# A change to a kernel

A Trainium2 kernel in raw Bass for eight cores. Each change is traced through the code before it is run; then its result is given, and at the end why.

## The inputs

The reference program's inputs, by name, type and shape, before any split over the cores:

~~~text
x: float32 [8, 128, 256]
ctx_2048: float32 [8, 128, 256]
mask_BxS2_bk0: bool [8, 128]
g_xattn: float32 [2]
g_ffn: float32 [2]
L0_ffn_gate_w: float32 [256, 8]
L0_ffn_gate_b: float32 [8]
L0_ffn_w1: float32 [8, 256, 1024]
L0_ffn_b1: float32 [8, 1024]
L0_ffn_w2: float32 [8, 1024, 256]
L0_ffn_b2: float32 [8, 256]
L1_ffn_gate_w: float32 [64, 256]
L1_ffn_experts_w1: float32 [64, 176, 256]
L1_ffn_experts_w2: float32 [64, 256, 176]
L1_ffn_shared_gate_up: float32 [704, 256]
L1_ffn_shared_down: float32 [256, 352]
~~~

## The kernel

This version passes the check below. Parts that the changes do not touch are left out, as marked.

~~~python
import math
import concourse.bass as bass
from concourse import mybir
from contextlib import ExitStack
F32 = mybir.dt.float32
F32R = mybir.dt.float32r
U8 = mybir.dt.uint8
ALU = mybir.AluOpType
ACT = mybir.ActivationFunctionType
AX_X = mybir.AxisListType.X
CORES = 8
P = 128
B, S, D = 8, 128, 256
KD = D // P
E0, F0, TOP0 = 8, 1024, 2
E1, I1, TOP1, SH1 = 64, 176, 6, 352
EPS = 1e-5
NEG = -1e30
LEAST_MAX, LEAST_SUM = -1e29, 1e-30
UNIT = 512
CHUNKS = UNIT // P
PER_EXPERT0 = F0 // UNIT
FIRST1 = E0 * PER_EXPERT0
UNITS = FIRST1 + E1 * I1 // UNIT
UP, DOWN = KD * UNIT, CHUNKS * D
HALVES = slice(0, CHUNKS // 2), slice(CHUNKS // 2, CHUNKS)
REP = P // E1
SH_CHUNKS = -(-SH1 // P)
SH_PAD = SH_CHUNKS * P
SH_UP, SH_DOWN = KD * 2 * SH_PAD, SH_CHUNKS * D
PAIR_SLOTS, SPLIT_SLOTS, HID_SLOTS = 12, 6, 3
X_T, CTX_T, X, MASK = 0, D, 2 * D, 3 * D
GAINS = MASK + S // 4
CTX = GAINS + 4
GATE0 = CTX + D
GATE_B = GATE0 + KD * E0
B1 = GATE_B + E0
GATE1 = B1 + FIRST1 * CHUNKS
PACK = GATE1 + KD * E1
WARM_START, WARM_SCORE0, WARM_SOFTMAX0, WARM_NORM2 = 8, 2, 5, 2
ROUTE_STEP, TURN_STEP, B2_STEP = 1, 4, 6
CATCH_UP, LEAD = 7, 2
def split_by(v):
    if v >= FIRST1:
        return v + LEAD
    return max(1, v) if v <= CATCH_UP else v + 1
def split_in(v):
    return range(split_by(v), min(split_by(v + 1), FIRST1 if v < FIRST1 else UNITS))
def place(v):
    return v if v < FIRST1 else v + 1
SHARED_PLACE = FIRST1
def ups_through(v):
    return v + 1 if v < FIRST1 else v + 3
def flamingo_kernel(nc, pack, b2, w_first, w_pairs, w_last, w_sh_up, w_sh_down, out):
    with ExitStack() as stack:
        def sb(name, shape, dt=F32):
            return stack.enter_context(nc.sbuf_tensor(name, shape, dt))
        def sem(name):
            return stack.enter_context(nc.semaphore(name))
        packed = sb("packed", [P, PACK])
        x_in_t = packed[:, X_T:CTX_T].rearrange("p (k s) -> p k s", k=KD)
        ctx_t = packed[:, CTX_T:X].rearrange("p (k m) -> p k m", k=KD)
        mask_sb = packed[:, MASK:GAINS].bitcast(U8)
        ctx_tg = sb("ctx_tg", [P, KD, S])
        ctx_sb = packed[:, CTX:GATE0]
        gate_sb = [packed[:, GATE0:GATE_B].rearrange("p (k e) -> p k e", k=KD),
                   packed[:, GATE1:PACK].rearrange("p (k e) -> p k e", k=KD)]
        gate_b = packed[:, GATE_B:B1]
        gains = packed[:, GAINS:CTX]
        b2_sb = sb("b2_sb", [E0, D])
        xs = packed[:, X:MASK]
        xn = sb("xn", [P, D])
        xr_t = sb("xr_t", [P, KD, S])
        rstd_on_all = sb("rstd_on_all", [P, S])
# ... lines 75 to 79 left out
        ctx_c = sb("ctx_c", [P, D])
        ctx_low = sb("ctx_low", [P, 1])
        xc_t = sb("xc_t", [P, KD, S])
        xt = sb("xt", [P, KD, S])
        tanh_g = sb("tanh_g", [P, 4])
        ident = sb("ident", [P, P])
        mean_of = sb("mean_of", [P, P])
        minus_half = sb("minus_half", [P, 1])
        stats = sb("stats", [P, 9])
        mean_var = sb("mean_var", [P, 2])
        mean0 = sb("mean0", [P, 1])
        rstd = sb("rstd", [P, 1])
        masked = sb("masked", [P, S])
        zeros = nc.const_aps.tensor(0.0, (P, P), F32)
        probs = sb("probs", [P, S])
        probs_t = sb("probs_t", [P, S])
        score_scale = sb("score_scale", [P, 1])
        minus_scale = sb("minus_scale", [P, 1])
        row_max = sb("row_max", [P, 1])
        neg_max = sb("neg_max", [P, 1])
        row_sum = sb("row_sum", [P, 1])
        row_inv = sb("row_inv", [P, 1])
        row_gain = sb("row_gain", [P, 1])
        row_gate = sb("row_gate", [P, 1])
        minus_mean = sb("minus_mean", [P, 1])
        score1 = sb("score1", [P, KD, D])
        logits = sb("logits", [P, E0])
        shifted = sb("shifted", [P, E0])
# ... lines 108 to 125 left out
        def bank(name):
            return stack.enter_context(nc.psum_tensor(name, [P, 512], F32))
        ps_up = [bank(f"ps_up{i}") for i in range(3)]
        ps_o = [bank(f"ps_o{i}") for i in range(2)]
        ps_a, ps_b, ps_m = bank("ps_a"), bank("ps_b"), bank("ps_m")
        ps_turn = [ps_a, ps_b]
        first_in, second_in, third_in, gate1_in, b2_in, sh_up_in, sh_down_in, stored = (
            sem(n) for n in ("first_in", "second_in", "third_in", "gate1_in", "b2_in", "sh_up_in", "sh_down_in", "stored"))
        first_up_in = sem("first_up_in")
        pair_in = [sem(f"pair_in{s}") for s in range(PAIR_SLOTS)]
        const_ready, vec, gains_ready = (sem(n) for n in ("const_ready", "vec", "gains_ready"))
        mean_done, xc_ready, var_ready, rstd_ready, xt_ready, sums_ready = (
            sem(n) for n in ("mean_done", "xc_ready", "var_ready", "rstd_ready", "xt_ready", "sums_ready"))
        xn_ready = [sem(f"xn_ready{k}") for k in range(KD)]
        x_ready, x_turned, x_kept, mean_spread, rstd_spread = (
            sem(n) for n in ("x_ready", "x_turned", "x_kept", "mean_spread", "rstd_spread"))
        x_low_ready, gate_ready, act_scaled = (
            sem(n) for n in ("x_low_ready", "gate_ready", "act_scaled"))
        ctx_mean_done, ctx_low_ready, ctx_c_ready, read0_mean, normal_ready = (
            sem(n) for n in ("ctx_mean_done", "ctx_low_ready", "ctx_c_ready", "read0_mean", "normal_ready"))
        score0_done, max_ready, scales_ready, probs_ready, probs_turned, probs_t_ready, read0_done = (
            sem(n) for n in ("score0_done", "max_ready", "scales_ready", "probs_ready", "probs_turned", "probs_t_ready", "read0_done"))
        score1_done, score1_ready, read1_done = (sem(n) for n in ("score1_done", "score1_ready", "read1_done"))
        logits_done, shifted_ready, expo_ready = (sem(n) for n in ("logits_done", "shifted_ready", "expo_ready"))
        comb_ready, comb_turned, comb0_t_ready, comb1_t_ready, b2_done = (
# ... lines 151 to 155 left out
        def up_of(v):
            return weights_sb[:, (v - 1) % PAIR_SLOTS, 0:UP].rearrange("p (k f) -> p k f", k=KD)
        def down_of(v):
            return weights_sb[:, v % PAIR_SLOTS, UP:UP + DOWN]
        block = stack.enter_context(nc.Block())
        @block.sync
        def _(sp):
            def load_pair(v):
                if v >= PAIR_SLOTS - 1:
                    sp.wait_ge(up_done, ups_through(v - PAIR_SLOTS + 1))
                if v >= PAIR_SLOTS:
                    sp.wait_ge(w_lo, v - PAIR_SLOTS + 1)
                if v < UNITS - 1:
                    sp.dma_start(weights_sb[:, v % PAIR_SLOTS], w_pairs[v]).then_inc(pair_in[v % PAIR_SLOTS], 16)
                else:
                    sp.dma_start(down_of(v), w_last).then_inc(pair_in[v % PAIR_SLOTS], 16)
            sp.dma_start(packed[:, X_T:CTX_T], pack[:, X_T:CTX_T]).then_inc(first_in, 16)
            sp.dma_start(packed[:, CTX:GATE1], pack[:, CTX:GATE1]).then_inc(third_in, 16)
            sp.dma_start(up_of(0).rearrange("p k f -> p (k f)"), w_first).then_inc(first_up_in, 16)
            for v in range(FIRST1):
                load_pair(v)
            sp.dma_start(packed[:, GATE1:PACK], pack[:, GATE1:PACK]).then_inc(gate1_in, 16)
            sp.dma_start(sh_up_sb[:].rearrange("p k f -> p (k f)"), w_sh_up).then_inc(sh_up_in, 16)
            sp.dma_start(sh_down_sb[:], w_sh_down).then_inc(sh_down_in, 16)
            for v in range(FIRST1, UNITS):
                load_pair(v)
            sp.wait_ge(x_final, 1)
            sp.dma_start(out, xs).then_inc(stored, 16)
            sp.wait_ge(stored, 16)
        @block.gpsimd
        def _(pool):
            def root(n):
                pool.wait_ge(var_ready, n + 1)
                pool.tensor_tensor(rstd[:], mean_var[:, 1:2], minus_half[:], ALU.pow).then_inc(rstd_ready, 1)
            pool.memset(ident[:], 0.0).then_inc(const_ready, 1)
            pool.wait_ge(const_ready, 1)
            pool.affine_select(out=ident[:], in_=ident[:], compare_op=ALU.not_equal, fill=1.0, base=0,
                               pattern=[[-1, P]], channel_multiplier=1).then_inc(const_ready, 1)
            pool.memset(mean_of[:], 1.0 / D).then_inc(const_ready, 1)
            pool.memset(minus_half[:], -0.5).then_inc(const_ready, 1)
            pool.memset(base_e[:], math.e).then_inc(const_ready, 1)
            pool.wait_ge(const_ready, 5)
            root(0)
            pool.wait_ge(rstd_ready, 1)
            pool.tensor_scalar(minus_scale[:], rstd[:], -float(D) ** -0.5, None, ALU.mult).then_inc(scales_ready, 1)
            pool.tensor_scalar(score_scale[:], rstd[:], float(D) ** -0.5, None, ALU.mult).then_inc(scales_ready, 1)
            root(1)
            pool.wait_ge(shifted_ready, 1)
            pool.tensor_tensor(pext[0][:, 0:E0], base_e[:], shifted[:], ALU.pow).then_inc(expo_ready, 1)
            root(2)
            root(3)
        @block.tensor
        def _(pe):
            def keep_warm(times):
                for _ in range(times):
                    nc.tensor.matmul(ps_up[2][:, 0:P], zeros, zeros, start=True, stop=True)
            def spread_deviation(n):
                pe.wait_ge(rstd_ready, n + 1)
                nc.tensor.transpose(ps_b[:, 0:S], rstd[:].broadcast_to([P, P]), ident[:]).then_inc(rstd_spread, 1)
            def first_use(layer, k):
                pe.wait_ge(xt_ready, KD * layer + k + 1)
            def free_bank(task):
                if task - 3 == SHARED_PLACE + 1:
                    pe.wait_ge(scaled, 1)
                elif task >= 3:
                    pe.wait_ge(act_done, task - 2 if task - 3 <= SHARED_PLACE else task - 3)
                return ps_up[task % 3]
            def up(v):
                task = ups_through(v) - 1
                dst = free_bank(task)
                if v == 0:
                    pe.wait_ge(first_up_in, 16)
                else:
                    pe.wait_ge(pair_in[(v - 1) % PAIR_SLOTS], 16 * ((v - 1) // PAIR_SLOTS + 1))
                for c in range(CHUNKS):
                    for k in range(KD):
                        if v == 0 and c == 0:
                            pe.wait_ge(x_kept, k + 1)
                        if v == 1 and c == 0:
                            first_use(0, k)
                        m = nc.tensor.matmul(dst[:, c * S:(c + 1) * S], up_of(v)[:, k, c * P:(c + 1) * P],
                                             (xr_t if v == 0 else xt)[:, k, :], start=k == 0, stop=k == KD - 1)
                    if v == 0 and c == 1:
                        spread_deviation(1)
                m.then_inc(up_done, 1)
            def up_shared_part(part):
                pe.wait_ge(sh_up_in, 16)
                dst = free_bank(SHARED_PLACE + part)
                for c in range(SH_CHUNKS):
                    for k in range(KD):
                        first = part * SH_PAD + c * P
                        m = nc.tensor.matmul(dst[:, c * S:(c + 1) * S], sh_up_sb[:, k, first:first + P],
                                             xc_t[:, k, :], start=k == 0, stop=k == KD - 1)
                m.then_inc(up_done, 1)
            def down_together(at, v, dst, start, stop):
                pe.wait_ge(w_lo, v + 1)
                pe.wait_ge(hid_lo_done, at + 1)
# ... lines 253 to 261 left out
                m.then_inc(down_done, 1)
            def multiply_down(at, chunks, weights, dst, start, stop):
                pe.wait_ge(hid_lo_done, at + 1)
                for c in range(chunks):
                    hi, lo = hid_hi[:, at % HID_SLOTS, c, :], hid_lo[:, at % HID_SLOTS, c, :]
                    cols = slice(c * D, (c + 1) * D)
                    nc.tensor.matmul(dst[:].rearrange("p (h d) -> p h d", h=2), hi, weights[:, :, cols],
                                     start=start and c == 0, stop=False)
                    m = nc.tensor.matmul(dst[:, D:2 * D], lo, weights[:, 0, cols], start=False,
                                         stop=stop and c == chunks - 1)
                m.then_inc(down_done, 1)
            def down0(v):
                expert, part = divmod(v, PER_EXPERT0)
                if part == 0 and expert >= 2:
                    pe.wait_ge(added, expert - 1)
                down_together(v, v, ps_o[expert % 2][:, 0:D], part == 0, part == PER_EXPERT0 - 1)
            def down_shared():
                pe.wait_ge(sh_lo, 1)
                multiply_down(SHARED_PLACE, SH_CHUNKS, sh_split[:], ps_o[0], True, False)
            def down1(v):
                pe.wait_ge(w_lo, v + 1)
                multiply_down(place(v), CHUNKS, split[:, v % SPLIT_SLOTS], ps_o[0], False, v == UNITS - 2)
            def gather_turned(k):
                for h in range(KD):
                    m = nc.tensor.matmul(ps_up[0][:, h * S:(h + 1) * S], score1[:, k, h * P:(h + 1) * P],
                                         ctx_tg[:, k, :], start=False, stop=k == KD - 1 and h == KD - 1)
                return m
            def gate(layer):
                dst = (ps_m[:, 0:E0], ps_o[1][:, D:D + E1])[layer]
                for k in range(KD):
                    m = nc.tensor.matmul(dst, (xt, xc_t)[layer][:, k, :], gate_sb[layer][:, k, :], start=k == 0,
                                         stop=k == KD - 1)
                m.then_inc(logits_done, 1)
            keep_warm(WARM_START)
            pe.wait_ge(const_ready, 3)
            pe.wait_ge(first_in, 16)
            for k in range(KD):
                m = nc.tensor.matmul(ps_a[:, 0:S], mean_of[:], x_in_t[:, k, :], start=k == 0, stop=k == KD - 1)
            m.then_inc(mean_done, 1)
            keep_warm(WARM_SCORE0)
            pe.wait_ge(second_in, 16)
            pe.wait_ge(xc_ready, 1)
            for k in range(KD):
                m = nc.tensor.matmul(ps_o[0][:, 0:S], xc_t[:, k, :], ctx_t[:, k, :], start=k == 0, stop=k == KD - 1)
            m.then_inc(score0_done, 1)
            for k in range(KD):
                m = nc.tensor.matmul(ps_m[:, 0:1], ctx_t[:, k, :], mean_of[:, 0:1], start=k == 0, stop=k == KD - 1)
            m.then_inc(ctx_mean_done, 1)
            keep_warm(WARM_SOFTMAX0)
            pe.wait_ge(probs_ready, 1)
            nc.tensor.transpose(ps_b[:, 0:S], probs[:], ident[:]).then_inc(probs_turned, 1)
            pe.wait_ge(probs_t_ready, 1)
            pe.wait_ge(ctx_c_ready, 1)
            for k in range(KD):
                nc.tensor.matmul((ps_o[1], ps_a)[k][:, 0:P], probs_t[:], ctx_c[:, k * P:(k + 1) * P], start=True,
                                 stop=True).then_inc(read0_done, 1)
            nc.tensor.matmul(ps_m[:, 0:1], probs_t[:], ctx_low[:], start=True, stop=True).then_inc(read0_mean, 1)
            for k in range(KD):
                pe.wait_ge(x_ready, k + 1)
                nc.tensor.transpose(ps_up[k][:, 0:S], xn[:, k * P:(k + 1) * P], ident[:]).then_inc(x_turned, 1)
            up(0)
            up(1)
            gate(0)
            for v in range(2, FIRST1):
                up(v)
                if v == TURN_STEP:
                    pe.wait_ge(comb_ready, 1)
                    nc.tensor.transpose(ps_m[0:E0, 0:S], comb0[:], ident[:]).then_inc(comb_turned, 1)
                if v == B2_STEP:
                    pe.wait_ge(b2_in, 16)
                    pe.wait_ge(comb0_t_ready, 1)
                    nc.tensor.matmul(ps_a[:, 0:D], comb0_t[:], b2_sb[:], start=True, stop=True).then_inc(b2_done, 1)
                down0(v - 2)
            down0(FIRST1 - 2)
            down0(FIRST1 - 1)
            pe.wait_ge(added, E0)
            nc.tensor.matmul(ps_m[:, 0:D], ident[:], xs, start=True, stop=False)
            for h in range(KD):
                nc.tensor.matmul(ps_up[0][:, h * S:(h + 1) * S], xs[:, h * P:(h + 1) * P], ident[:], start=h == 0,
                                 stop=False)
            pe.wait_ge(var_ready, 3)
            nc.tensor.matmul(ps_o[0][:, 0:S], mean_var[:, 0:1].broadcast_to([P, P]), ident[:], start=True, stop=False)
            keep_warm(WARM_NORM2)
            for k in range(KD):
                pe.wait_ge(xn_ready[k], 1)
                nc.tensor.matmul(ps_turn[k][:, 0:D], xn[:, k * P:(k + 1) * P], ctx_sb, start=True, stop=True
                                 ).then_inc(score1_done, 1)
            pe.wait_ge(ctx_tg_ready, 1)
            pe.wait_ge(score1_ready, 1)
            gather_turned(0)
            for k in range(KD):
                pe.wait_ge(sums_ready, k + 1)
                m = nc.tensor.matmul(ps_o[0][:, 0:S], score_sum[:, k:k + 1].broadcast_to([P, P]),
                                     ctx_tg_mean[:, k, :], start=False, stop=k == KD - 1)
            m.then_inc(mean_spread, 1)
            pe.wait_ge(score1_ready, KD)
            gather_turned(1).then_inc(x_turned, 1)
            for k in range(KD):
                m = nc.tensor.matmul(ps_m[:, 0:D], ctx_tg[:, k, :], score1[:, k, :], start=False, stop=k == KD - 1)
            m.then_inc(read1_done, 1)
            pe.wait_ge(xc_ready, 2)
            pe.wait_ge(gate1_in, 16)
            gate(1)
            up_shared_part(0)
# ... lines 366 to 382 left out
        def _(act):
            def upper_weights(v):
                act.wait_ge(pair_in[v % PAIR_SLOTS], 16 * (v // PAIR_SLOTS + 1))
                if v >= SPLIT_SLOTS:
                    act.wait_ge(down_done, place(v - SPLIT_SLOTS) + 1)
                nc.scalar.activation(split[:, v % SPLIT_SLOTS, 0, :], down_of(v), ACT.Copy
                                     ).then_inc(w_hi, 1)
            def upper_shared():
                act.wait_ge(sh_down_in, 16)
                nc.scalar.activation(sh_split[:, 0, :], sh_down_sb[:], ACT.Copy).then_inc(sh_hi, 1)
            def upper_hidden(at, chunks):
                act.wait_ge(scaled, at - SHARED_PLACE + 1)
                act.wait_ge(down_done, at - HID_SLOTS + 1)
                nc.scalar.activation(hid_hi[:, at % HID_SLOTS, 0:chunks, :], hid[:, at % 2, 0:chunks, :], ACT.Copy
                                     ).then_inc(hid_hi_done, 1)
            def gelu(v):
                if v == 0:
                    act.wait_ge(normal_ready, 1)
                act.wait_ge(up_done, ups_through(v))
                if v >= 2:
                    act.wait_ge(hid_lo_done, v - 1)
                for c in range(CHUNKS):
                    col = B1 + v * CHUNKS + c
                    src = act_sb[:, 0, c, :] if v == 0 else ps_up[v % 3][:, c * S:(c + 1) * S]
                    m = nc.scalar.activation(hid[:, v % 2, c, :], src, ACT.Gelu_apprx_tanh, bias=packed[:, col:col + 1])
                m.then_inc(act_done, 1)
            def silu(at, task, chunks):
                act.wait_ge(up_done, task + 1)
                if at >= SHARED_PLACE + 2:
                    act.wait_ge(scaled, at - SHARED_PLACE - 1)
                src = ps_up[task % 3][:, 0:chunks * S]
                if at == SHARED_PLACE:
                    act.wait_ge(gate_ready, 1)
                    src = gate_half[:].rearrange("p c s -> p (c s)")
                nc.scalar.activation(act_sb[:, at % 2, 0:chunks, :].rearrange("p c s -> p (c s)"), src, ACT.Silu
                                     ).then_inc(act_done, 1)
            act.dma_start(packed[:, CTX_T:CTX], pack[:, CTX_T:CTX]).then_inc(second_in, 16)
            act.dma_start(b2_sb[:], b2).then_inc(b2_in, 16)
            nc.scalar.preload_act_table(ACT.Exp)
            act.wait_ge(second_in, 16)
            nc.scalar.activation(tanh_g[:], gains, ACT.Tanh).then_inc(gains_ready, 1)
            act.wait_ge(ctx_mean_done, 1)
            nc.scalar.activation(ctx_low[:], ps_m[:, 0:1], ACT.Copy, scale=-1.0).then_inc(ctx_low_ready, 1)
            act.wait_ge(max_ready, 1)
            act.wait_ge(scales_ready, 2)
            nc.scalar.activation(probs[:], masked[:], ACT.Exp, bias=neg_max[:], scale=score_scale[:]
                                 ).then_inc(probs_ready, 1)
            act.wait_ge(ctx_low_ready, 1)
            act.wait_ge(third_in, 16)
            nc.scalar.activation(ctx_c[:], ctx_sb, ACT.Identity, bias=ctx_low[:]).then_inc(ctx_c_ready, 1)
            act.wait_ge(probs_turned, 1)
            nc.scalar.activation(probs_t[:], ps_b[:, 0:S], ACT.Copy).then_inc(probs_t_ready, 1)
            nc.scalar.preload_act_table(ACT.Gelu_apprx_tanh)
            for k in range(KD):
                act.wait_ge(x_turned, k + 1)
                nc.scalar.activation(xr_t[:, k, :], ps_up[k][:, 0:S], ACT.Copy).then_inc(x_kept, 1)
            upper_weights(0)
            for v in range(FIRST1):
                gelu(v)
                if v == TURN_STEP:
                    act.wait_ge(comb_turned, 1)
                    nc.scalar.activation(comb0_t[:], ps_m[0:E0, 0:S], ACT.Copy).then_inc(comb0_t_ready, 1)
                for u in split_in(v):
                    upper_weights(u)
# ... lines 447 to 449 left out
            act.wait_ge(x_low_ready, 1)
            act.wait_ge(rstd_ready, 3)
            nc.scalar.activation(xn[:, P:D], x_low[:, P:D], ACT.Copy, scale=rstd[:]).then_inc(xn_ready[1], 1)
            for k in range(KD):
                act.wait_ge(score1_done, k + 1)
# ... lines 455 to 457 left out
            for u in range(FIRST1 + 1, FIRST1 + LEAD):
                upper_weights(u)
            act.wait_ge(var_ready, 4)
            nc.scalar.activation(xs, ps_m[:, 0:D], ACT.Copy).then_inc(x_saved, 1)
            act.wait_ge(shifted_ready, 2)
            nc.scalar.activation(pext[1][:, 0:E1], ps_o[1][:, D:D + E1], ACT.Exp, bias=neg_max[:], scale=rstd[:]
# ... lines 464 to 475 left out
            for half in HALVES:
                nc.scalar.activation(act_sb[:, at % 2, half, :], ps_up[(ups_through(UNITS - 1) - 1) % 3][:].rearrange(
                    "p (c s) -> p c s", c=CHUNKS)[:, half, :], ACT.Silu).then_inc(act_done, 1)
            act.wait_ge(down_done, at - HID_SLOTS + 1)
            for h, half in enumerate(HALVES):
# ... lines 481 to 484 left out
        def _(dve):
            count = [0]
            def link(ins):
                count[0] += 1
                ins.then_inc(vec, 1)
                dve.wait_ge(vec, count[0])
            def count_in(ins):
                count[0] += 1
                ins.then_inc(vec, 1)
            def statistics(x):
                link(nc.vector.bn_stats(stats[:, 0:6], x))
                nc.vector.bn_aggr(mean_var[:], stats[:]).then_inc(var_ready, 1)
            def lower_weights(v):
                dve.wait_ge(w_hi, v + 1)
                slot = v % SPLIT_SLOTS
                nc.vector.tensor_tensor(split[:, slot, 1, :], down_of(v),
                                        split[:, slot, 0, :].bitcast(F32), ALU.subtract).then_inc(w_lo, 1)
            def lower_shared():
                dve.wait_ge(sh_hi, 1)
                nc.vector.tensor_tensor(sh_split[:, 1, :], sh_down_sb[:], sh_split[:, 0, :].bitcast(F32),
                                        ALU.subtract).then_inc(sh_lo, 1)
            def lower_hidden(at, chunks):
                slot = at % HID_SLOTS
                nc.vector.tensor_tensor(hid_lo[:, slot, 0:chunks, :], hid[:, at % 2, 0:chunks, :],
                                        hid_hi[:, slot, 0:chunks, :].bitcast(F32), ALU.subtract
                                        ).then_inc(hid_lo_done, 1)
            def split_hidden0(v):
                dve.wait_ge(act_done, v + 1)
                if v >= HID_SLOTS:
                    dve.wait_ge(down_done, v - HID_SLOTS + 1)
                link(nc.vector.tensor_copy(hid_hi[:, v % HID_SLOTS], hid[:, v % 2]))
                lower_hidden(v, CHUNKS)
            def shift0():
                dve.wait_ge(logits_done, 1)
                link(nc.vector.tensor_tensor(logits[:], ps_m[:, 0:E0], gate_b, ALU.add))
                link(nc.vector.tensor_reduce(row_max[:], logits[:], AX_X, ALU.max))
                nc.vector.tensor_scalar(shifted[:], logits[:], row_max[:], None, ALU.subtract
                                        ).then_inc(shifted_ready, 1)
            def shift1():
                dve.wait_ge(logits_done, 2)
                link(nc.vector.tensor_reduce(row_max[:], ps_o[1][:, D:D + E1], AX_X, ALU.max))
                dve.wait_ge(rstd_ready, 4)
                nc.vector.tensor_scalar(neg_max[:], row_max[:], -1.0, rstd[:], ALU.mult, ALU.mult
                                        ).then_inc(shifted_ready, 1)
            def choose(layer):
                n, top = ((E0, TOP0), (E1, TOP1))[layer]
                dve.wait_ge(expo_ready, layer + 1)
                link(nc.vector.max(top8[:], pext[layer][:]))
                count_in(nc.vector.tensor_reduce(row_sum[:], top8[:, 0:top], AX_X, ALU.add))
                link(nc.vector.memset(top8[:, top:8], -1.0))
                count_in(nc.vector.match_replace(prep[layer][:], top8[:], pext[layer][:], 0.0))
                link(nc.vector.reciprocal(row_inv[:], row_sum[:]))
                if layer == 0:
                    count_in(nc.vector.tensor_tensor(row_inv[:], row_inv[:], tanh_g[:, 2:3], ALU.mult))
                link(nc.vector.tensor_tensor(chosen[:, 0:n], pext[layer][:, 0:n], prep[layer][:, 0:n], ALU.subtract))
            def route0():
                choose(0)
                nc.vector.tensor_scalar(comb0[:], chosen[:, 0:E0], row_inv[:], None, ALU.mult
                                        ).then_inc(comb_ready, 1)
            def route1():
                choose(1)
                nc.vector.tensor_scalar(comb1[:], chosen[:].unsqueeze(2).broadcast_to([P, E1, REP]), row_inv[:], None,
                                        ALU.mult).then_inc(comb_ready, 1)
            def add_expert(e):
                dve.wait_ge(down_done, PER_EXPERT0 * (e + 1))
                nc.vector.scalar_tensor_tensor(xs, ps_o[e % 2][:, 0:D], comb0[:, e:e + 1], xs, ALU.mult, ALU.add
                                               ).then_inc(added, 1)
                dve.wait_ge(added, e + 1)
            def scale(v):
                at = place(v)
                dve.wait_ge(act_done, at + 1)
                if at >= SHARED_PLACE + 2:
                    dve.wait_ge(hid_hi_done, at - SHARED_PLACE - 1)
                dve.wait_ge(hid_lo_done, at - 1)
                nc.vector.tensor_tensor(hid[:, at % 2], act_sb[:, at % 2],
                                        comb1_t[:].unsqueeze(1).broadcast_to([P, CHUNKS, S]), ALU.mult
                                        ).then_inc(scaled, 1)
            def lower_hidden1(at, chunks):
                dve.wait_ge(hid_hi_done, at - SHARED_PLACE + 1)
                lower_hidden(at, chunks)
            nc.vector.memset(masked[:], NEG)
            nc.vector.memset(pext[0][:], -1.0)
            nc.vector.memset(stats[:, 6:8], 0.0)
            nc.vector.memset(stats[:, 8:9], D * EPS)
            link(nc.vector.memset(pext[1][:], -1.0))
            dve.wait_ge(first_in, 16)
            dve.wait_ge(mean_done, 1)
            nc.vector.tensor_tensor(xc_t[:], x_in_t, ps_a[:, 0:S].unsqueeze(1).broadcast_to([P, KD, S]), ALU.subtract
                                    ).then_inc(xc_ready, 1)
            dve.wait_ge(second_in, 16)
            statistics(xs)
            dve.wait_ge(score0_done, 1)
            link(nc.vector.copy_predicated(masked[:], mask_sb, ps_o[0][:, 0:S]))
            link(nc.vector.tensor_reduce(row_max[:], masked[:], AX_X, ALU.max))
            dve.wait_ge(scales_ready, 1)
            nc.vector.tensor_scalar(neg_max[:], row_max[:], LEAST_MAX, minus_scale[:], ALU.max, ALU.mult
                                    ).then_inc(max_ready, 1)
            dve.wait_ge(gains_ready, 1)
            count_in(nc.vector.tensor_scalar(row_gate[:], row_max[:], NEG, tanh_g[:, 0:1], ALU.is_gt, ALU.mult))
            count_in(nc.vector.tensor_scalar(xn[:], xs, mean_var[:, 0:1], None, ALU.subtract))
            count_in(nc.vector.tensor_copy(mean0[:], mean_var[:, 0:1]))
            dve.wait_ge(probs_ready, 1)
            link(nc.vector.tensor_reduce(row_sum[:], probs[:], AX_X, ALU.add))
            link(nc.vector.tensor_scalar(row_sum[:], row_sum[:], LEAST_SUM, None, ALU.max))
            link(nc.vector.reciprocal(row_inv[:], row_sum[:]))
            link(nc.vector.tensor_tensor(row_gain[:], row_inv[:], row_gate[:], ALU.mult))
            for k in range(KD):
                half = slice(k * P, (k + 1) * P)
                dve.wait_ge(read0_done, k + 1)
                nc.vector.scalar_tensor_tensor(xn[:, half], (ps_o[1], ps_a)[k][:, 0:P], row_gain[:], xn[:, half],
                                               ALU.mult, ALU.add).then_inc(x_ready, 1)
            dve.wait_ge(x_ready, KD)
            statistics(xn[:])
            dve.wait_ge(read0_mean, 1)
            link(nc.vector.scalar_tensor_tensor(minus_mean[:], ps_m[:, 0:1], row_gain[:], mean0[:], ALU.mult,
                                                ALU.subtract))
            count_in(nc.vector.tensor_scalar(xs, xn[:], minus_mean[:], None, ALU.subtract))
            dve.wait_ge(x_kept, KD)
            dve.wait_ge(rstd_spread, 1)
            for k in range(KD):
                nc.vector.tensor_tensor(xt[:, k, :], xr_t[:, k, :], ps_b[:, 0:S], ALU.mult).then_inc(xt_ready, 1)
            link(nc.vector.tensor_copy(rstd_on_all[:], ps_b[:, 0:S]))
            dve.wait_ge(up_done, 1)
            nc.vector.tensor_tensor(act_sb[:, 0], ps_up[0][:].rearrange("p (c s) -> p c s", c=CHUNKS),
                                    rstd_on_all[:].unsqueeze(1).broadcast_to([P, CHUNKS, S]), ALU.mult
                                    ).then_inc(normal_ready, 1)
            lower_weights(0)
            shift0()
# ... lines 613 to 629 left out
            statistics(xs)
            dve.wait_ge(var_ready, 3)
            nc.vector.tensor_scalar(x_low[:], xs, mean_var[:, 0:1], None, ALU.subtract).then_inc(x_low_ready, 1)
            dve.wait_ge(x_low_ready, 1)
            dve.wait_ge(rstd_ready, 3)
            nc.vector.tensor_scalar(xn[:, 0:P], x_low[:, 0:P], rstd[:], None, ALU.mult).then_inc(xn_ready[0], 1)
            lower_weights(FIRST1)
            for k in range(KD):
                dve.wait_ge(score1_ready, k + 1)
                nc.vector.tensor_reduce(score_sum[:, k:k + 1], score1[:, k, :], AX_X, ALU.add).then_inc(sums_ready, 1)
            dve.wait_ge(mean_spread, 1)
            link(nc.vector.tensor_copy(mean_on_all[:], ps_o[0][:, 0:S]))
# ... lines 642 to 697 left out
def kernel(**inputs):
# ... lines 699 to 702 left out
    def up_units(cols, width):
        return cols.reshape(KD, P, -1, width).transpose(2, 1, 0, 3).reshape(-1, P, KD * width)
    def down_units(rows, n):
        return rows.reshape(-1, n, P, D).transpose(0, 2, 1, 3).reshape(-1, P, n * D)
    def by_chunk(rows):
        return rows.reshape(E1, I1 // REP, REP, D).transpose(1, 0, 2, 3).reshape(E1 * I1, D)
# ... lines 709 to 716 left out
    w_sh_down = down_units(np.concatenate([a["L1_ffn_shared_down"].T, gap]), SH_CHUNKS)[0]
    def by_feature(cols):
        return cols.reshape(KD, P, -1).transpose(1, 0, 2).reshape(P, -1)
    def on_all(row):
        return np.repeat(row[None], P, axis=0)
    gains = np.concatenate([a["g_xattn"], a["g_ffn"]])
# ... lines 723 to 725 left out
    for core in range(CORES):
        x, ctx = a["x"][core], a["ctx_2048"][core]
        mask = on_all(a["mask_BxS2_bk0"][core].astype(np.uint8)).view(np.float32)
        own = {
            "pack": np.concatenate([by_feature(x.T), by_feature(ctx.T), x, mask, on_all(gains), ctx,
                                    by_feature(a["L0_ffn_gate_w"]), on_all(a["L0_ffn_gate_b"]),
                                    a["L0_ffn_b1"].reshape(-1, P).T, by_feature(a["L1_ffn_gate_w"].T)], axis=1),
        }
        maps.append({f"in_{k}": np.ascontiguousarray(v) for k, v in {**own, **shared}.items()})
    nc = bacc.Bacc("TRN2", target_bir_lowering=False, num_devices=1)
    args = {n: nc.dram_tensor(n, v.shape, mybir.dt.from_np(v.dtype), kind="ExternalInput").ap()
            for n, v in maps[0].items()}
    out = nc.dram_tensor("out_x", (S, D), F32, kind="ExternalOutput").ap()
# ... lines 739 to 743 left out
~~~

## The check

Each version is built for the chip and then run in the instruction-level simulator with its race detector on. The run must end, and the outputs must be finite and agree with the reference within bounds. A version can fail by a data race, a semaphore race, a deadlock, NaN or inf, wrong values, a read of memory that it has not written, or a refusal by the build. The simulator fills memory that was never written with NaN and refuses most reads of bytes that still belong to an earlier tile.

## Change 1, to the kernel above

~~~diff
--- before.py
+++ after.py
@@ -29,15 +29,14 @@
 SH_PAD = SH_CHUNKS * P
 SH_UP, SH_DOWN = KD * 2 * SH_PAD, SH_CHUNKS * D
 PAIR_SLOTS, SPLIT_SLOTS, HID_SLOTS = 12, 6, 3
-X_T, CTX_T, X, MASK = 0, D, 2 * D, 3 * D
+X_T, CTX_T, MASK = 0, D, 2 * D
 GAINS = MASK + S // 4
-CTX = GAINS + 4
-GATE0 = CTX + D
+GATE0 = GAINS + 4
 GATE_B = GATE0 + KD * E0
 B1 = GATE_B + E0
 GATE1 = B1 + FIRST1 * CHUNKS
 PACK = GATE1 + KD * E1
-WARM_START, WARM_SCORE0, WARM_SOFTMAX0, WARM_NORM2 = 8, 2, 5, 2
+WARM_START, WARM_SOFTMAX0, WARM_NORM2 = 8, 1, 2
 ROUTE_STEP, TURN_STEP, B2_STEP = 1, 4, 6
 CATCH_UP, LEAD = 7, 2
 def split_by(v):
@@ -59,16 +58,17 @@
             return stack.enter_context(nc.semaphore(name))
         packed = sb("packed", [P, PACK])
         x_in_t = packed[:, X_T:CTX_T].rearrange("p (k s) -> p k s", k=KD)
-        ctx_t = packed[:, CTX_T:X].rearrange("p (k m) -> p k m", k=KD)
+        ctx_t = packed[:, CTX_T:MASK].rearrange("p (k m) -> p k m", k=KD)
         mask_sb = packed[:, MASK:GAINS].bitcast(U8)
         ctx_tg = sb("ctx_tg", [P, KD, S])
-        ctx_sb = packed[:, CTX:GATE0]
+        ctx_rows = sb("ctx_rows", [P, D])
         gate_sb = [packed[:, GATE0:GATE_B].rearrange("p (k e) -> p k e", k=KD),
                    packed[:, GATE1:PACK].rearrange("p (k e) -> p k e", k=KD)]
         gate_b = packed[:, GATE_B:B1]
-        gains = packed[:, GAINS:CTX]
+        gains = packed[:, GAINS:GATE0]
         b2_sb = sb("b2_sb", [E0, D])
-        xs = packed[:, X:MASK]
+        x_rows = sb("x_rows", [P, D])
+        xs = x_rows[:]
         xn = sb("xn", [P, D])
         xr_t = sb("xr_t", [P, KD, S])
         rstd_on_all = sb("rstd_on_all", [P, S])
@@ -87,21 +87,19 @@
         minus_half = sb("minus_half", [P, 1])
         stats = sb("stats", [P, 9])
         mean_var = sb("mean_var", [P, 2])
-        mean0 = sb("mean0", [P, 1])
         rstd = sb("rstd", [P, 1])
-        masked = sb("masked", [P, S])
+        masked = sb("masked", [P, S + 1])
         zeros = nc.const_aps.tensor(0.0, (P, P), F32)
-        probs = sb("probs", [P, S])
+        probs = sb("probs", [P, S + 1])
         probs_t = sb("probs_t", [P, S])
+        probs_g = sb("probs_g", [P, S])
         score_scale = sb("score_scale", [P, 1])
-        minus_scale = sb("minus_scale", [P, 1])
         row_max = sb("row_max", [P, 1])
         neg_max = sb("neg_max", [P, 1])
         row_sum = sb("row_sum", [P, 1])
         row_inv = sb("row_inv", [P, 1])
         row_gain = sb("row_gain", [P, 1])
         row_gate = sb("row_gate", [P, 1])
-        minus_mean = sb("minus_mean", [P, 1])
         score1 = sb("score1", [P, KD, D])
         logits = sb("logits", [P, E0])
         shifted = sb("shifted", [P, E0])
@@ -129,22 +127,24 @@
         ps_o = [bank(f"ps_o{i}") for i in range(2)]
         ps_a, ps_b, ps_m = bank("ps_a"), bank("ps_b"), bank("ps_m")
         ps_turn = [ps_a, ps_b]
-        first_in, second_in, third_in, gate1_in, b2_in, sh_up_in, sh_down_in, stored = (
-            sem(n) for n in ("first_in", "second_in", "third_in", "gate1_in", "b2_in", "sh_up_in", "sh_down_in", "stored"))
+        first_in, second_in, gate1_in, b2_in, sh_up_in, sh_down_in, stored = (
+            sem(n) for n in ("first_in", "second_in", "gate1_in", "b2_in", "sh_up_in", "sh_down_in", "stored"))
         first_up_in = sem("first_up_in")
         pair_in = [sem(f"pair_in{s}") for s in range(PAIR_SLOTS)]
         const_ready, vec, gains_ready = (sem(n) for n in ("const_ready", "vec", "gains_ready"))
         mean_done, xc_ready, var_ready, rstd_ready, xt_ready, sums_ready = (
             sem(n) for n in ("mean_done", "xc_ready", "var_ready", "rstd_ready", "xt_ready", "sums_ready"))
         xn_ready = [sem(f"xn_ready{k}") for k in range(KD)]
-        x_ready, x_turned, x_kept, mean_spread, rstd_spread = (
-            sem(n) for n in ("x_ready", "x_turned", "x_kept", "mean_spread", "rstd_spread"))
+        rows_turned, ctx_turned, ctx_rows_ready, gain_ready, gain_spread, probs_g_ready = (
+            sem(n) for n in ("rows_turned", "ctx_turned", "ctx_rows_ready", "gain_ready", "gain_spread", "probs_g_ready"))
+        x_turned, x_kept, mean_spread, rstd_spread = (
+            sem(n) for n in ("x_turned", "x_kept", "mean_spread", "rstd_spread"))
         x_low_ready, gate_ready, act_scaled = (
             sem(n) for n in ("x_low_ready", "gate_ready", "act_scaled"))
-        ctx_mean_done, ctx_low_ready, ctx_c_ready, read0_mean, normal_ready = (
-            sem(n) for n in ("ctx_mean_done", "ctx_low_ready", "ctx_c_ready", "read0_mean", "normal_ready"))
-        score0_done, max_ready, scales_ready, probs_ready, probs_turned, probs_t_ready, read0_done = (
-            sem(n) for n in ("score0_done", "max_ready", "scales_ready", "probs_ready", "probs_turned", "probs_t_ready", "read0_done"))
+        ctx_mean_done, ctx_low_ready, ctx_c_ready, normal_ready = (
+            sem(n) for n in ("ctx_mean_done", "ctx_low_ready", "ctx_c_ready", "normal_ready"))
+        score0_done, max_ready, scale_ready, probs_ready, probs_turned, probs_t_ready, read0_done = (
+            sem(n) for n in ("score0_done", "max_ready", "scale_ready", "probs_ready", "probs_turned", "probs_t_ready", "read0_done"))
         score1_done, score1_ready, read1_done = (sem(n) for n in ("score1_done", "score1_ready", "read1_done"))
         logits_done, shifted_ready, expo_ready = (sem(n) for n in ("logits_done", "shifted_ready", "expo_ready"))
         comb_ready, comb_turned, comb0_t_ready, comb1_t_ready, b2_done = (
@@ -170,7 +170,6 @@
                 else:
                     sp.dma_start(down_of(v), w_last).then_inc(pair_in[v % PAIR_SLOTS], 16)
             sp.dma_start(packed[:, X_T:CTX_T], pack[:, X_T:CTX_T]).then_inc(first_in, 16)
-            sp.dma_start(packed[:, CTX:GATE1], pack[:, CTX:GATE1]).then_inc(third_in, 16)
             sp.dma_start(up_of(0).rearrange("p k f -> p (k f)"), w_first).then_inc(first_up_in, 16)
             for v in range(FIRST1):
                 load_pair(v)
@@ -197,8 +196,7 @@
             pool.wait_ge(const_ready, 5)
             root(0)
             pool.wait_ge(rstd_ready, 1)
-            pool.tensor_scalar(minus_scale[:], rstd[:], -float(D) ** -0.5, None, ALU.mult).then_inc(scales_ready, 1)
-            pool.tensor_scalar(score_scale[:], rstd[:], float(D) ** -0.5, None, ALU.mult).then_inc(scales_ready, 1)
+            pool.tensor_scalar(score_scale[:], rstd[:], float(D) ** -0.5, None, ALU.mult).then_inc(scale_ready, 1)
             root(1)
             pool.wait_ge(shifted_ready, 1)
             pool.tensor_tensor(pext[0][:, 0:E0], base_e[:], shifted[:], ALU.pow).then_inc(expo_ready, 1)
@@ -235,7 +233,7 @@
                             first_use(0, k)
                         m = nc.tensor.matmul(dst[:, c * S:(c + 1) * S], up_of(v)[:, k, c * P:(c + 1) * P],
                                              (xr_t if v == 0 else xt)[:, k, :], start=k == 0, stop=k == KD - 1)
-                    if v == 0 and c == 1:
+                    if v == 0 and c == 2:
                         spread_deviation(1)
                 m.then_inc(up_done, 1)
             def up_shared_part(part):
@@ -289,7 +287,7 @@
             def gate(layer):
                 dst = (ps_m[:, 0:E0], ps_o[1][:, D:D + E1])[layer]
                 for k in range(KD):
-                    m = nc.tensor.matmul(dst, (xt, xc_t)[layer][:, k, :], gate_sb[layer][:, k, :], start=k == 0,
+                    m = nc.tensor.matmul(dst, (xr_t, xc_t)[layer][:, k, :], gate_sb[layer][:, k, :], start=k == 0,
                                          stop=k == KD - 1)
                 m.then_inc(logits_done, 1)
             keep_warm(WARM_START)
@@ -298,7 +296,10 @@
             for k in range(KD):
                 m = nc.tensor.matmul(ps_a[:, 0:S], mean_of[:], x_in_t[:, k, :], start=k == 0, stop=k == KD - 1)
             m.then_inc(mean_done, 1)
-            keep_warm(WARM_SCORE0)
+            for k in range(KD):
+                m = nc.tensor.matmul(ps_o[1][:, k * P:(k + 1) * P], x_in_t[:, k, :], ident[:], start=k == 0,
+                                     stop=k == KD - 1)
+            m.then_inc(rows_turned, 1)
             pe.wait_ge(second_in, 16)
             pe.wait_ge(xc_ready, 1)
             for k in range(KD):
@@ -307,21 +308,31 @@
             for k in range(KD):
                 m = nc.tensor.matmul(ps_m[:, 0:1], ctx_t[:, k, :], mean_of[:, 0:1], start=k == 0, stop=k == KD - 1)
             m.then_inc(ctx_mean_done, 1)
+            for k in range(KD):
+                m = nc.tensor.matmul(ps_a[:, k * P:(k + 1) * P], ctx_t[:, k, :], ident[:], start=k == 0,
+                                     stop=k == KD - 1)
+            m.then_inc(ctx_turned, 1)
+            for k in range(KD):
+                nc.tensor.matmul(ps_up[k][:, 0:S], ident[:], xc_t[:, k, :], start=True, stop=False)
+            pe.wait_ge(var_ready, 1)
+            for k in range(KD):
+                nc.tensor.matmul(ps_o[1][:, k * P:(k + 1) * P], x_in_t[:, k, :], ident[:], start=k == 0, stop=False)
             keep_warm(WARM_SOFTMAX0)
             pe.wait_ge(probs_ready, 1)
-            nc.tensor.transpose(ps_b[:, 0:S], probs[:], ident[:]).then_inc(probs_turned, 1)
-            pe.wait_ge(probs_t_ready, 1)
+            nc.tensor.transpose(ps_b[:, 0:S], probs[:, 0:S], ident[:]).then_inc(probs_turned, 1)
+            pe.wait_ge(gain_ready, 1)
+            pe.wait_ge(ctx_low_ready, 1)
+            nc.tensor.transpose(ps_m[:, 0:S], row_gain[:].broadcast_to([P, P]), ident[:]).then_inc(gain_spread, 1)
+            pe.wait_ge(probs_g_ready, 1)
             pe.wait_ge(ctx_c_ready, 1)
             for k in range(KD):
-                nc.tensor.matmul((ps_o[1], ps_a)[k][:, 0:P], probs_t[:], ctx_c[:, k * P:(k + 1) * P], start=True,
-                                 stop=True).then_inc(read0_done, 1)
-            nc.tensor.matmul(ps_m[:, 0:1], probs_t[:], ctx_low[:], start=True, stop=True).then_inc(read0_mean, 1)
-            for k in range(KD):
-                pe.wait_ge(x_ready, k + 1)
-                nc.tensor.transpose(ps_up[k][:, 0:S], xn[:, k * P:(k + 1) * P], ident[:]).then_inc(x_turned, 1)
+                nc.tensor.matmul(ps_up[k][:, 0:S], ctx_c[:, k * P:(k + 1) * P], probs_g[:], start=False, stop=True
+                                 ).then_inc(x_turned, 1)
+            pe.wait_ge(ctx_rows_ready, 1)
+            nc.tensor.matmul(ps_o[1][:, 0:D], probs_g[:], ctx_rows[:], start=False, stop=True).then_inc(read0_done, 1)
             up(0)
+            gate(0)
             up(1)
-            gate(0)
             for v in range(2, FIRST1):
                 up(v)
                 if v == TURN_STEP:
@@ -344,7 +355,7 @@
             keep_warm(WARM_NORM2)
             for k in range(KD):
                 pe.wait_ge(xn_ready[k], 1)
-                nc.tensor.matmul(ps_turn[k][:, 0:D], xn[:, k * P:(k + 1) * P], ctx_sb, start=True, stop=True
+                nc.tensor.matmul(ps_turn[k][:, 0:D], xn[:, k * P:(k + 1) * P], ctx_rows[:], start=True, stop=True
                                  ).then_inc(score1_done, 1)
             pe.wait_ge(ctx_tg_ready, 1)
             pe.wait_ge(score1_ready, 1)
@@ -416,26 +427,26 @@
                     src = gate_half[:].rearrange("p c s -> p (c s)")
                 nc.scalar.activation(act_sb[:, at % 2, 0:chunks, :].rearrange("p c s -> p (c s)"), src, ACT.Silu
                                      ).then_inc(act_done, 1)
-            act.dma_start(packed[:, CTX_T:CTX], pack[:, CTX_T:CTX]).then_inc(second_in, 16)
+            act.dma_start(packed[:, CTX_T:GATE1], pack[:, CTX_T:GATE1]).then_inc(second_in, 16)
             act.dma_start(b2_sb[:], b2).then_inc(b2_in, 16)
             nc.scalar.preload_act_table(ACT.Exp)
             act.wait_ge(second_in, 16)
             nc.scalar.activation(tanh_g[:], gains, ACT.Tanh).then_inc(gains_ready, 1)
             act.wait_ge(ctx_mean_done, 1)
             nc.scalar.activation(ctx_low[:], ps_m[:, 0:1], ACT.Copy, scale=-1.0).then_inc(ctx_low_ready, 1)
+            act.wait_ge(ctx_low_ready, 1)
+            act.wait_ge(ctx_turned, 1)
+            nc.scalar.activation(ctx_c[:], ps_a[:, 0:D], ACT.Identity, bias=ctx_low[:]).then_inc(ctx_c_ready, 1)
             act.wait_ge(max_ready, 1)
-            act.wait_ge(scales_ready, 2)
-            nc.scalar.activation(probs[:], masked[:], ACT.Exp, bias=neg_max[:], scale=score_scale[:]
+            act.wait_ge(scale_ready, 1)
+            nc.scalar.activation(probs[:, 0:S], masked[:, 0:S], ACT.Exp, bias=neg_max[:], scale=score_scale[:]
                                  ).then_inc(probs_ready, 1)
-            act.wait_ge(ctx_low_ready, 1)
-            act.wait_ge(third_in, 16)
-            nc.scalar.activation(ctx_c[:], ctx_sb, ACT.Identity, bias=ctx_low[:]).then_inc(ctx_c_ready, 1)
             act.wait_ge(probs_turned, 1)
             nc.scalar.activation(probs_t[:], ps_b[:, 0:S], ACT.Copy).then_inc(probs_t_ready, 1)
-            nc.scalar.preload_act_table(ACT.Gelu_apprx_tanh)
             for k in range(KD):
                 act.wait_ge(x_turned, k + 1)
                 nc.scalar.activation(xr_t[:, k, :], ps_up[k][:, 0:S], ACT.Copy).then_inc(x_kept, 1)
+            nc.scalar.preload_act_table(ACT.Gelu_apprx_tanh)
             upper_weights(0)
             for v in range(FIRST1):
                 gelu(v)
@@ -516,7 +527,8 @@
                 lower_hidden(v, CHUNKS)
             def shift0():
                 dve.wait_ge(logits_done, 1)
-                link(nc.vector.tensor_tensor(logits[:], ps_m[:, 0:E0], gate_b, ALU.add))
+                dve.wait_ge(rstd_ready, 2)
+                link(nc.vector.scalar_tensor_tensor(logits[:], ps_m[:, 0:E0], rstd[:], gate_b, ALU.mult, ALU.add))
                 link(nc.vector.tensor_reduce(row_max[:], logits[:], AX_X, ALU.max))
                 nc.vector.tensor_scalar(shifted[:], logits[:], row_max[:], None, ALU.subtract
                                         ).then_inc(shifted_ready, 1)
@@ -562,7 +574,9 @@
             def lower_hidden1(at, chunks):
                 dve.wait_ge(hid_hi_done, at - SHARED_PLACE + 1)
                 lower_hidden(at, chunks)
-            nc.vector.memset(masked[:], NEG)
+            nc.vector.memset(masked[:, 0:S], NEG)
+            nc.vector.memset(masked[:, S:S + 1], LEAST_MAX)
+            nc.vector.memset(probs[:, S:S + 1], LEAST_SUM)
             nc.vector.memset(pext[0][:], -1.0)
             nc.vector.memset(stats[:, 6:8], 0.0)
             nc.vector.memset(stats[:, 8:9], D * EPS)
@@ -571,34 +585,29 @@
             dve.wait_ge(mean_done, 1)
             nc.vector.tensor_tensor(xc_t[:], x_in_t, ps_a[:, 0:S].unsqueeze(1).broadcast_to([P, KD, S]), ALU.subtract
                                     ).then_inc(xc_ready, 1)
+            dve.wait_ge(rows_turned, 1)
+            statistics(ps_o[1][:, 0:D])
             dve.wait_ge(second_in, 16)
-            statistics(xs)
             dve.wait_ge(score0_done, 1)
-            link(nc.vector.copy_predicated(masked[:], mask_sb, ps_o[0][:, 0:S]))
+            link(nc.vector.copy_predicated(masked[:, 0:S], mask_sb, ps_o[0][:, 0:S]))
             link(nc.vector.tensor_reduce(row_max[:], masked[:], AX_X, ALU.max))
-            dve.wait_ge(scales_ready, 1)
-            nc.vector.tensor_scalar(neg_max[:], row_max[:], LEAST_MAX, minus_scale[:], ALU.max, ALU.mult
-                                    ).then_inc(max_ready, 1)
+            dve.wait_ge(rstd_ready, 1)
+            nc.vector.scalar_tensor_tensor(neg_max[:], row_max[:], -float(D) ** -0.5, rstd[:], ALU.mult, ALU.mult
+                                           ).then_inc(max_ready, 1)
             dve.wait_ge(gains_ready, 1)
-            count_in(nc.vector.tensor_scalar(row_gate[:], row_max[:], NEG, tanh_g[:, 0:1], ALU.is_gt, ALU.mult))
-            count_in(nc.vector.tensor_scalar(xn[:], xs, mean_var[:, 0:1], None, ALU.subtract))
-            count_in(nc.vector.tensor_copy(mean0[:], mean_var[:, 0:1]))
+            count_in(nc.vector.tensor_scalar(row_gate[:], row_max[:], LEAST_MAX, tanh_g[:, 0:1], ALU.is_gt, ALU.mult))
+            dve.wait_ge(ctx_c_ready, 1)
+            nc.vector.tensor_copy(ctx_rows[:], ps_a[:, 0:D]).then_inc(ctx_rows_ready, 1)
             dve.wait_ge(probs_ready, 1)
             link(nc.vector.tensor_reduce(row_sum[:], probs[:], AX_X, ALU.add))
-            link(nc.vector.tensor_scalar(row_sum[:], row_sum[:], LEAST_SUM, None, ALU.max))
             link(nc.vector.reciprocal(row_inv[:], row_sum[:]))
-            link(nc.vector.tensor_tensor(row_gain[:], row_inv[:], row_gate[:], ALU.mult))
-            for k in range(KD):
-                half = slice(k * P, (k + 1) * P)
-                dve.wait_ge(read0_done, k + 1)
-                nc.vector.scalar_tensor_tensor(xn[:, half], (ps_o[1], ps_a)[k][:, 0:P], row_gain[:], xn[:, half],
-                                               ALU.mult, ALU.add).then_inc(x_ready, 1)
-            dve.wait_ge(x_ready, KD)
-            statistics(xn[:])
-            dve.wait_ge(read0_mean, 1)
-            link(nc.vector.scalar_tensor_tensor(minus_mean[:], ps_m[:, 0:1], row_gain[:], mean0[:], ALU.mult,
-                                                ALU.subtract))
-            count_in(nc.vector.tensor_scalar(xs, xn[:], minus_mean[:], None, ALU.subtract))
+            nc.vector.tensor_tensor(row_gain[:], row_inv[:], row_gate[:], ALU.mult).then_inc(gain_ready, 1)
+            dve.wait_ge(probs_t_ready, 1)
+            dve.wait_ge(gain_spread, 1)
+            nc.vector.tensor_tensor(probs_g[:], probs_t[:], ps_m[:, 0:S], ALU.mult).then_inc(probs_g_ready, 1)
+            dve.wait_ge(read0_done, 1)
+            statistics(ps_o[1][:, 0:D])
+            count_in(nc.vector.tensor_copy(xs, ps_o[1][:, 0:D]))
             dve.wait_ge(x_kept, KD)
             dve.wait_ge(rstd_spread, 1)
             for k in range(KD):
@@ -727,7 +736,7 @@
         x, ctx = a["x"][core], a["ctx_2048"][core]
         mask = on_all(a["mask_BxS2_bk0"][core].astype(np.uint8)).view(np.float32)
         own = {
-            "pack": np.concatenate([by_feature(x.T), by_feature(ctx.T), x, mask, on_all(gains), ctx,
+            "pack": np.concatenate([by_feature(x.T), by_feature(ctx.T), mask, on_all(gains),
                                     by_feature(a["L0_ffn_gate_w"]), on_all(a["L0_ffn_gate_b"]),
                                     a["L0_ffn_b1"].reshape(-1, P).T, by_feature(a["L1_ffn_gate_w"].T)], axis=1),
         }
~~~

### Trace

1. The diff, hunk by hunk.
 - Constants: X and CTX leave the pack, MASK becomes 512, WARM_SCORE0 goes, WARM_SOFTMAX0 becomes 1.
 - Buffers: `ctx_rows`, `x_rows` (now `xs`) and `probs_g` are added. `mean0`, `minus_scale` and `minus_mean` go. `masked` and `probs` gain a column.
 - Semaphores: six are added, three removed, and `scales_ready` becomes `scale_ready`.
 - SP: the third load goes. Pool: one scale instead of two.
 - PE `up(0)`: the deviation spread moves to c == 2. `gate(0)` reads `xr_t` and moves before `up(1)`.
 - PE front: rows are turned into `ps_o[1]`, ctx into `ps_a`, `xc_t` is copied into `ps_up[0..1]`, the gain is spread in `ps_m`, and the read accumulates in `ps_up[k]` and `ps_o[1]`.
 - PE norm 2: `ctx_rows` replaces `ctx_sb`.
 - ACT: a wider load; `ctx_c` comes from `ps_a`; the Gelu preload is later.
 - DVE: `shift0` multiplies by `rstd`; the memsets are split; statistics read PSUM; the softmax tail is rewritten.
 - Host: `pack` loses x and ctx.

2. Offsets. CTX_T=256, MASK=512, GAINS=544, GATE0=548, GATE_B=564, B1=572, GATE1=572+16*4=636, PACK=764. The host columns are 256+256+32+4+16+8+64+128=764, in the same order. ACT loads 256:636, SP loads 0:256 and 636:764, so every column has a writer.

3. Which waits went with `third_in`? Its bytes held ctx, the gate weights, `gate_b` and B1. They now arrive with `second_in`, except ctx. PE, ACT and DVE each run `wait_ge(second_in, 16)` before `gate(0)`, `gelu(0)` and `shift0`. Those reads stay covered.

4. `ident` is read earlier. PE runs `pe.wait_ge(const_ready, 3)`, then the mean matmuls, then `matmul(ps_o[1]..., x_in_t[:, k, :], ident[:], ...)`. The first three increments come from the memset, `affine_select` and `mean_of`, in that order; the Trainium skill's PSUM page calls the GpSimd queue strict FIFO. `mean_of`, the third, is already needed at this count, and `affine_select` precedes it.

5. Written bits in `ps_o[1]`. k=0 has start=True on columns 0:128 and clears the whole bank's bits. k=1, without start, finds 128:256 clear and overwrites. So the bank holds x by rows. DVE runs `wait_ge(rows_turned, 1)` and `statistics(ps_o[1][:, 0:D])`; `bn_stats` is linked before `bn_aggr` increments `var_ready`. PE waits `var_ready` 1 before writing the same pair again, again with start only at k=0. The read then comes with start=False over 0:256, where all bits are set, so it adds. The accumulation rule on the Trainium skill's PSUM page gives x + probs_g.T @ ctx_rows.

6. Could another start clear `ps_up[0]` or `ps_up[1]` between `ident @ xc_t` and the read? The instructions between write `ps_o[1]`, `ps_up[2]` (keep_warm), `ps_b` and `ps_m`. No bank is shared, so `ctx_c.T @ probs_g` adds to the centred x. `xc_t` was covered by `xc_ready` 1.

7. `ps_a`. The mean is read by DVE for `xc_t`; PE waited `xc_ready` 1 before the ctx turn. ACT reads after `ctx_turned`, DVE copies `ctx_rows` after `ctx_c_ready`, so the two readers do not meet in the bank. The next PE write is at B2_STEP, and PE has by then passed `wait_ge(ctx_rows_ready, 1)`.

8. `ps_m` and `ps_b`. The gain transpose waits for `ctx_low_ready` 1, so ACT's read of column 0 is over. DVE multiplies after `gain_spread`; PE waits `probs_g_ready` and only later runs `gate(0)` into `ps_m`. ACT's read of `ps_b` ends at `probs_t_ready`, which DVE awaits before `probs_g`; PE's wait on `probs_g_ready` therefore also covers the later `spread_deviation(1)`.

9. `ps_up` handover. `up(0)` waits `x_kept` 1 before the first write to `ps_up[0]`, and `x_kept` 2 before k=1. `up(1)` writes `ps_up[1]`, after `x_kept` 2. `gate(0)` reads both halves of `xr_t`, likewise after `x_kept` 2.

10. `ps_o[1]` next. DVE runs statistics and the counted copy to `xs` after `read0_done`. The next writer is `down0(2)` through `down_together`, partly left out, whose printed lines wait `w_lo` 3 and `hid_lo_done` 3. Those increments come from DVE after `link(tensor_copy(rstd_on_all...))`, whose `vec` count includes the `xs` copy. The reads are finished by then. `ps_o[0]`, read by `copy_predicated`, is likewise safe.

11. `rstd` and `mean_var` reuse. `root(1)` overwrites `rstd` after `var_ready` 2. The readers of the old value are `score_scale` on Pool and `neg_max` on DVE. ACT waits `max_ready` and `scale_ready` before `probs_ready`, DVE waits `probs_ready`, and `var_ready` 2 follows, so both are done. The second statistics overwrite `mean_var` after DVE waited `rstd_ready` 1. `shift0` waits `rstd_ready` 2, and `root(2)` needs `var_ready` 3, which comes after the linked logits.

12. Values. `row_max` includes -1e29, as the old clamp did. For a fully masked row, `row_max > LEAST_MAX` is an equality of the same fp32 value, giving gate 0; exp gets a huge negative argument and yields 0; the sum is 1e-30 and its reciprocal 1e30; gain 0. No inf appears. For other rows 1e-30 is negligible beside a sum of at least about 1. `neg_max` is row_max * -(D^-0.5) * rstd, as before. The gate logits are (xr @ W) * rstd + b, equal to xt @ W + b because rstd is per row. The old `xs` restored x plus the full read; the new copy holds that directly. `xr_t` is centred x plus the gained read of centred ctx, as before.

13. New columns. `masked[:, S]` and `probs[:, S]` are written by DVE memsets ahead of `link(memset(pext[1]))` in the same FIFO, before either reduction. ACT writes only 0:S of `probs`, and PE transposes only 0:S.

14. Legality. `probs_g` and the logits each take one PSUM tensor; `neg_max` takes none. `bn_stats` reads fp32 PSUM at column 0. The new outputs are SBUF fp32. The new matmul outputs are at most 256 fp32 columns, inside one bank. Pool touches no PSUM.

15. Is there a cycle? PE up to `ctx_turned` needs only `xc_ready` and loads. DVE's first statistics need `rows_turned`, which PE issues earlier. ACT's `ctx_c` precedes its `max_ready` wait and needs only PE. DVE's wait on `ctx_c_ready` follows its own `max_ready` increment. `gain_ready` needs `probs_ready`; `read0_done` needs `probs_g_ready`, `ctx_c_ready` and `ctx_rows_ready`; `spread_deviation(1)` needs `var_ready` 2, fed by `read0_done`, which PE issued before `up(0)`. `gate(0)` needs no DVE result beyond these, and `up(1)` gets `xt_ready` after `rstd_spread`. Every chain ends.

16. Space and names. `packed` loses 2048 bytes per partition, `ctx_rows` and `x_rows` return 2048, `probs_g` adds 512 and the rest nearly cancels. The growth is about half a KiB; several allocations are left out, so the total cannot be formed. Semaphores grow by three. In the printed lines no removed name is still used. `kernel` is partly left out, but the pack order is printed.

17. Weighing. No fault was met. The riskiest new access is the accumulation into `ps_o[1]` over a bank DVE has just read; `pe.wait_ge(var_ready, 1)` closes it, with the second start=k == 0 pair renewing the bits. The forecast is a pass, with the unseen SBUF total as residual doubt.

Verdict before the run: it passes the check (chance of passing: 88 in 100).

### Result

The version passed the check. It also gave the right result on a Trainium2 chip.

## Why change 1 passed

A near version failed with a data race:

~~~text
PsumBankConflict: PSUM bank conflict (core 0): Activation READ(ps_a) and the earlier DVE READ(ps_a) both use PSUM bank 5, partitions 0-31, and nothing orders them: the earlier instruction is DVE instruction #15 and engine Activation is only synchronized with DVE instructions through #8.
Prior Instruction I-1527 : DVE TensorCopy wait:S[ctx_turned]>=1 out=[dt.float32@ctx_rows_set:[[256, 128], [1, 256]]] in=[dt.float32@ps_a_set:[[512, 128], [1, 256]]]  update:S[ctx_rows_ready]++1
[cut]
~~~

From that version to this one:

~~~diff
--- before.py
+++ after.py
@@ -37,5 +37,5 @@
 GATE1 = B1 + FIRST1 * CHUNKS
 PACK = GATE1 + KD * E1
-WARM_START, WARM_SOFTMAX0, WARM_NORM2 = 8, 2, 2
+WARM_START, WARM_SOFTMAX0, WARM_NORM2 = 8, 1, 2
 ROUTE_STEP, TURN_STEP, B2_STEP = 1, 4, 6
 CATCH_UP, LEAD = 7, 2
@@ -315,4 +315,7 @@
             for k in range(KD):
                 nc.tensor.matmul(ps_up[k][:, 0:S], ident[:], xc_t[:, k, :], start=True, stop=False)
+            pe.wait_ge(var_ready, 1)
+            for k in range(KD):
+                nc.tensor.matmul(ps_o[1][:, k * P:(k + 1) * P], x_in_t[:, k, :], ident[:], start=k == 0, stop=False)
             keep_warm(WARM_SOFTMAX0)
             pe.wait_ge(probs_ready, 1)
@@ -594,5 +597,5 @@
             dve.wait_ge(gains_ready, 1)
             count_in(nc.vector.tensor_scalar(row_gate[:], row_max[:], LEAST_MAX, tanh_g[:, 0:1], ALU.is_gt, ALU.mult))
-            dve.wait_ge(ctx_turned, 1)
+            dve.wait_ge(ctx_c_ready, 1)
             nc.vector.tensor_copy(ctx_rows[:], ps_a[:, 0:D]).then_inc(ctx_rows_ready, 1)
             dve.wait_ge(probs_ready, 1)
~~~

The easiest place to break was `ps_a`, which has two readers on different engines once ctx is turned into it. ACT reads it for `ctx_c[:], ps_a[:, 0:D]` and DVE for `tensor_copy(ctx_rows[:], ps_a[:, 0:D])`.

In the near version DVE waited only for `ctx_turned`, the same PE event that ACT waits for, so both engines could read the bank together. The message names exactly this pair: the Activation read and the earlier DVE read, both on PSUM bank 5, with nothing ordering them. Two reads are enough. That rule comes from the message and from the Trainium skill's PSUM page, which measured ScalarE-read with VectorE-read on one bank and quadrant raising the collision error.

Here `dve.wait_ge(ctx_c_ready, 1)` makes the copy start only after ACT's read has completed, because the increment sits on the activation itself. The next PE write to the bank comes at `B2_STEP`, after PE has passed `pe.wait_ge(ctx_rows_ready, 1)`.

The other reused banks are ordered too: `ps_o[1]` is rewritten only after `pe.wait_ge(var_ready, 1)`, and `ps_m` takes the gain only after `ctx_low_ready`. The right result on the chip is a separate run; no run of the near version on a chip is shown.

The trace in hindsight. The forecast was right. Step 7 decided it: it noted that DVE copies `ctx_rows` after `ctx_c_ready`, "so the two readers do not meet in the bank", which is the pair in the near version's message. Step 17 ranked `ps_o[1]` as riskier, but step 7 had closed the bank that failed.

Step 15 is false twice. "needs only `xc_ready` and loads": PE also waits `const_ready` 3, from Pool. "needs only PE": ACT's `ctx_c` also follows `second_in` 16, a load, and its own `ctx_low_ready` 1. Neither adds a cycle. Step 1 is false in "a wider load": ACT's load shrank from 548 columns, 256:804, to 380, 256:636, although it now also brings the layer-0 gate weights, `gate_b` and B1.

Step 10 rested partly on the left-out part of `down_together`. The result settles step 16's doubts about the SBUF total and the left-out host lines.

To carry over. When a change gives one PSUM bank a second reader on another engine, check that one reader waits for the other's completion and not merely for the producer, since ScalarE and VectorE reads of one bank and quadrant collide.
